# A change to a kernel

A Trainium2 kernel in raw Bass. Each change is traced through the code before it is run; then its result is given, and at the end why.

## The inputs

The reference program's inputs, by name, type and shape:

~~~text
x: float32 [4, 256, 256]
fside_BxSxS_0: float32 [4, 256, 256]
cond_512: float32 [4, 64]
L0_cond_w: float32 [256]
L0_cond_u: float32 [256]
L0_attn_W: float32 [256, 256]
L0_attn_g1: float32 [16]
L0_attn_g2: float32 [16]
L0_attn_g3: float32 [16]
L0_cond2_w: float32 [256]
L0_cond2_u: float32 [256]
L0_ffn_weight: bfloat16 [256, 256]
L0_ffn_bias: bfloat16 [256]
L1_cond_w: float32 [256]
L1_cond_u: float32 [256]
L1_attn_w_q: float32 [256, 256]
L1_attn_w_k: float32 [256, 256]
L1_attn_w_v: float32 [256, 256]
L1_attn_w_o: float32 [256, 256]
L1_cond2_w: float32 [256]
L1_cond2_u: float32 [256]
L1_ffn_w1: float32 [1024, 256]
L1_ffn_w2: float32 [256, 1024]
~~~

## The kernel

This version passes the check below. Parts that the changes do not touch are left out, as marked.

~~~python
from contextlib import ExitStack
import numpy as np
import concourse.bass as bass
from concourse import mybir
ALU = mybir.AluOpType
ACT = mybir.ActivationFunctionType
AX = mybir.AxisListType.X
F32 = mybir.dt.float32
BF16 = mybir.dt.bfloat16
F16 = mybir.dt.float16
UP = 1024.0
FP8 = mybir.dt.float8e4
P = 128
B, T, C = 4, 256, 256
HALF = C // P
TT = T // P
SEG = HALF * T
N = B * SEG
H, D = 16, 16
SLOT = 32
CH = 4
PAIRS = H // 2
LAYERS = 4
HID = 4 * C
EXP30 = float(np.exp(np.float32(30.0)))
ROUND = 12582912.0
EPS_RMS = float(np.finfo(np.float32).eps)
EPS_Q8 = 1e-6
EPS_BIT = 1e-5
BLOCKED = -1e30
QSCALE = float(D) ** -0.5
LOADS = ["ld_k0", "ld_k1", "ld_k2", "ld_k3", "ld_x0", "ld_x1", "ld_x2", "ld_x3", "ld_vec", "ld_cond",
         "ld_ident", "ld_gains", "ld_gcol", "ld_attn0", "ld_ffn0", "ld_attn1", "ld_rope", "ld_w1", "ld_w2"]
STEPS = [
# ... lines 35 to 38 left out
    "tanh_done", "a_done", "x_done",
    "proj0_done", "sq0_done", "ss0_done", "rs0_done", "k0_done", "v0_done", "ktr0_done", "kT0_done", "qT0_done",
    "gains_done", "ln_bias","qk0_done", "e0_done", "sums_done", "pv0_done", "y0_done", "ytr0_done", "yT0_done",
    "out0_done", "vcols_done", "rows0_done", "turned0_done",
    "amax_done", "w8max_done", "w8bc_done", "w8_done", "xmax_done", "xbc_done", "xq8_done", "ffn0_done", "y8_done",
    "qkproj_done", "vproj_done", "v_ones", "rope_done", "qkp_done", "padq_done", "v1_done", "qtr_done", "qTb_done", "ktr_done",
    "kT1_done", "kTb_done", "mx_mm_done", "negmax_done", "qre_done", "qT1_done", "s1_done", "e1_done",
    "pv1_done", "rows1_done", "turned1_done", "y1_done", "ytr1_done", "yT1_done", "out1_done",
    "wabs_done", "wsum_done", "wscale_done", "wround_done", "wq_done", "tok_done", "x3_done", "xqb_done",
    "xqtr_done", "xqT_done", "hid_done", "relu_done", "rowscale_done", "sqr_done", "hq_done", "hqtr_done",
    "hqT_done", "ffn1_done", "res_done", "stored0", "stored1",
]
def build(nc, xT_d, kT_d, vec_d, cond_d, gains_d, gcol_d, attn0_d, ffn0_d, bias0_d, attn1_d, w1_d, w2_d,
          ident_d, rope_d, out_d):
    ctx = ExitStack()
    with ctx:
        def sb(name, shape, dt=F32):
            return ctx.enter_context(nc.sbuf_tensor(name, shape, dt))
        S = {n: ctx.enter_context(nc.semaphore(n)) for n in LOADS + STEPS}
        xT = sb("xT", [P, N])
        kT = sb("kT", [P, N])
        sg = sb("sg", [P, N])
        ek = sb("ek", [P, N])
        vf = sb("vf", [P, N])
        ekv = sb("ekv", [P, N])
        G = [sb(f"G{l}", [P, N]) for l in range(LAYERS)]
        RING = 3
        DT = [sb(f"DT{i}", [P, SEG + 8]) for i in range(2)]
        mid = sb("mid", [P, RING, 2, SEG])
        fwd = sb("fwd", [P, RING, 2, SEG])
        bwd = sb("bwd", [P, RING, 2, SEG])
        halfs = sb("halfs", [P, 2 * CH * T])
# ... lines 71 to 79 left out
        ident = sb("ident", [P, P])
        identb = sb("identb", [P, P], BF16)
        ones = sb("ones", [P, P])
# ... lines 83 to 97 left out
        TP = [sb(f"TP{i}", [P, CH, T]) for i in range(4)]
        E = sb("E", [P, 4, 2, 2 * T])
        vt = sb("vt", [P, 3, TT * H, 2 * D])
# ... lines 101 to 111 left out
        wsc = cond[:, 2, 16:24]
# ... lines 113 to 119 left out
        kT1 = [TP[0], TP[1], TP[2]]
        bfv = halfs[:].bitcast(BF16).rearrange("p (n c t) -> p n c t", n=4, c=CH)
        qTb = [bfv[:, 0], bfv[:, 1]]
        kTb = [bfv[:, 2], bfv[:, 3]]
# ... lines 124 to 144 stand in the diff
        hqT = [kT[:, HID + i * HID // 2:HID + (i + 1) * HID // 2].bitcast(BF16) for i in range(2)]
        PS = ctx.enter_context(nc.psum_tensor("PS", [P, 4, 512], F32))
        PM = ctx.enter_context(nc.psum_tensor("PM", [P, 2, 512], F32))
        PO = ctx.enter_context(nc.psum_tensor("PO", [P, 2, 512], F32))
        def seg(b, lo=0, n=SEG):
            return slice(b * SEG + lo, b * SEG + lo + n)
        def wkv_at(n):
# ... lines 152 to 164 stand in the diff
            return vt[:, buf, row, :]
# ... lines 166 to 175 stand in the diff
        RELU = (25, 27, 31, 33, 37, 38, 43, 43)
        HIDDEN_Q = (28, 28, 34, 34, 39, 39, 44, 44)
# ... lines 178 to 187 left out
        TURN_X = (20, 28, 34, 41)
        XQT = (21, 29, 35, 41)
# ... lines 190 to 195 stand in the diff
            return 2 if t < 4 else 2 * (t % 2)
        block = ctx.enter_context(nc.Block())
        @block.sync
        def _(sp):
            for b in range(B):
                sp.dma_start(kT[:, seg(b)], kT_d[:, seg(b)]).then_inc(S[f"ld_k{b}"], 16)
                if b == 0:
                    sp.dma_start(cond[:], cond_d.partition_broadcast(P)).then_inc(S["ld_cond"], 16)
                    sp.dma_start(vec[:], vec_d).then_inc(S["ld_vec"], 16)
            for b in range(B):
                sp.dma_start(xT[:, seg(b)], xT_d[:, seg(b)]).then_inc(S[f"ld_x{b}"], 16)
            sp.dma_start(w0[:], attn0_d).then_inc(S["ld_attn0"], 16)
            sp.dma_start(ident[:], ident_d).then_inc(S["ld_ident"], 16)
            sp.dma_start(gains[:], gains_d.partition_broadcast(P)).then_inc(S["ld_gains"], 16)
            sp.dma_start(gcol[:], gcol_d).then_inc(S["ld_gcol"], 16)
# ... lines 211 to 222 stand in the diff
            for i in range(2):
                sp.wait_ge(S[f"stored{i}"], 16 * B * TT // 2)
        @block.gpsimd
        def _(pool):
            count = [0]
            def link(ins):
                count[0] += 1
                ins.then_inc(S["pool_chain"], 1)
                pool.wait_ge(S["pool_chain"], count[0])
            def wkv(n):
# ... lines 233 to 242 stand in the diff
                    pool.wait_ge(S["pv0_done"], CH * (b - 1))
                nc.gpsimd.tensor_tensor(vt[:, b % 2, :, 0:D], kp[:, b % 2, 0:TT * H, 0:D],
                                        gains[:, 2, None, :].broadcast_to([P, TT * H, D]),
                                        ALU.mult).then_inc(S["v0_done"], 1)
            nc.gpsimd.memset(lnmin[:], 2.0 ** -60).then_inc(S["ln_bias"], 1)
            nc.gpsimd.memset(epsc[:], EPS_RMS).then_inc(S["pads_set"], 1)
            for i in range(2):
                nc.gpsimd.memset(DT[i][:, 0:SEG + 1:T], 0.0).then_inc(S["decay_edge"], 1)
            pool.wait_ge(S["cond_tanh"], 1)
            nc.gpsimd.tensor_scalar(fb[:], cth[:], 0.05, 0.45, ALU.mult, ALU.add).then_inc(S["decay_ready"], 1)
# ... lines 253 to 273 left out
            nc.gpsimd.memset(vt[:, :, :, D:2 * D], 1.0).then_inc(S["v_ones"], 1)
# ... lines 275 to 277 left out
            for u in range(TT):
                at = D + 1 + u
                link(nc.gpsimd.memset(kp[half[1], :, TT * H + u * H:TT * H + (u + 1) * H, at:at + 1], BLOCKED))
# ... lines 281 to 293 stand in the diff
            nc.scalar.preload_act_table_set("exp_and_others")
            def tanh(s, b):
                if s == 0:
                    act.wait_ge(S[f"ld_x{b}"], 16)
                else:
                    act.wait_ge(S["x_done"], B * (s - 1) + b + 1)
# ... lines 300 to 303 left out
                if s == 3:
                    act.wait_ge(S["vproj_done"], b + 1)
# ... lines 306 to 317 stand in the diff
                if n >= 2:
                    act.wait_ge(S["scan_done"], 4 * (n - 1))
                nc.scalar.activation(DT[n % 2][:, 0:SEG].rearrange("p (h t) -> p h t", t=T)[:, :, 1:T],
                                     dec[:, l, b, :, None].broadcast_to([P, HALF, T - 1]),
                                     ACT.Copy).then_inc(S["prep_done"], 1)
            def wkv(n):
                l, b, r = wkv_at(n)
                if n < EARLY:
                    act.wait_ge(S["den_early"], n + 1)
                else:
                    act.wait_ge(S[f"back_added{r}"], added(n))
                nc.scalar.activation(fwd[:, r, 0], fwd[:, r, 0], ACT.Ln, bias=lnmin[:]).then_inc(S["ln_done"], 1)
                act.wait_ge(S["ln_done"], n + 1)
                nc.scalar.activation(fwd[:, r, 0], fwd[:, r, 0], ACT.Exp, scale=-1.0).then_inc(S["rec_done"], 1)
# ... lines 332 to 363 left out
            def kT_copy(b):
# ... lines 365 to 368 left out
                nc.scalar.activation(khigh[b % 2], rows, ACT.Copy).then_inc(S["kT0_done"], 1)
                nc.scalar.activation(qhigh[b % 2], rows, ACT.Copy, scale=gq[:]).then_inc(S["kT0_done"], 1)
            def yT_copy(b, turned, used, done):
# ... lines 372 to 374 left out
                nc.scalar.activation(yT[:], PM[:, 1, :].rearrange("p (h t) -> p h t", h=HALF),
                                     ACT.Copy).then_inc(S[done], 1)
            def rows_copy(q, ready, used, done):
                act.wait_ge(S[ready], q + 1)
# ... lines 379 to 390 stand in the diff
                    prepare(n)
                if p < B * PAIRS:
# ... lines 393 to 395 left out
                    if p % 2 == 0:
                        nc.scalar.activation(E[:, p % 4], PS[:, 2 * (p % 2):2 * (p % 2) + 2, :], ACT.Exp,
                                             bias=negc[:], scale=escale[:]).then_inc(S["e0_done"], 1)
                    else:
# ... lines 400 to 402 left out
                        for i in range(2):
                            for v in range(TT):
                                nc.scalar.activation(E[:, p % 4, i, v * T:(v + 1) * T], PS[:, 2 + i, v * T:(v + 1) * T],
                                                     ACT.Exp, bias=negc[:], scale=escale[:],
                                                     accum_out=rsum[:, q % 2, 2 + i, v:v + 1]).then_inc(S["e0_done"], 1)
# ... lines 408 to 419 left out
            for b in range(B):
                act.wait_ge(S["ffn0_done"], b + 1)
                nc.scalar.activation(y8[:, b], PS[:, b, :], ACT.Copy, scale=sc8[:, 5:6]).then_inc(S["y8_done"], 1)
# ... lines 423 to 435 stand in the diff
                    act.wait_ge(S["ffn1_done"], t - 1)
                nc.scalar.activation(hqT[t % 2], PO[:, 0, :].bitcast(BF16), ACT.Copy,
                                     bias=-128.0).then_inc(S["hqT_done"], 1)
            def square(t):
# ... lines 440 to 444 left out
                nc.scalar.activation(hsq[t], hrelu[t], ACT.Square).then_inc(S["sqr_done"], 1)
            def x3_copy(b):
                act.wait_ge(S["tok_done"], b + 1)
                nc.scalar.activation(x3tok[b], PM[:, 1, :].rearrange("p (u c) -> p u c", u=TT),
                                     ACT.Copy).then_inc(S["x3_done"], 1)
            for p in SLOTS1:
# ... lines 451 to 461 stand in the diff
                    x3_copy(bb)
                if p >= B * PAIRS:
                    for t in due(HQT, p):
# ... lines 465 to 467 left out
                if 0 <= p < B * PAIRS:
                    if p >= 4:
                        act.wait_ge(S["pv1_done"], (p - 4) // 2 + 1)
                    for i in range(2):
                        act.wait_ge(S["s1_done"], 2 * p + i + 1)
                        nc.scalar.activation(E[:, p % 4, i, 0:384], PS[:, i, 0:384], ACT.Exp,
                                             scale=QSCALE).then_inc(S["e1_done"], 1)
                if p % 2 == 0 and 0 <= p // 2 - 2 < B * CH:
                    rows_copy(p // 2 - 2, "pv1_done", "turned1_done", "rows1_done")
                for bb in due(AT_V, p):
                    if bb == 0:
                        act.wait_ge(S["pv0_done"], B * CH)
# ... lines 480 to 492 stand in the diff
                    if bb >= 3:
# ... lines 494 to 502 stand in the diff
                    act.wait_ge(S["qre_done"], bb + 1)
                    if bb >= 2:
# ... lines 505 to 512 stand in the diff
            def link(ins):
                count[0] += 1
                ins.then_inc(S["dve_chain"], 1)
                dve.wait_ge(S["dve_chain"], count[0])
            def gate(n):
# ... lines 518 to 521 left out
                nc.vector.scalar_tensor_tensor(G[l][:, seg(b)], fwd[:, r, 0], 1e8, fwd[:, r, 1], ALU.min,
                                               ALU.mult).then_inc(S["gate_ready"], 1)
            def inputs(n):
                l, b, r = wkv_at(n)
                if l == 0:
                    dve.wait_ge(S["ek_raw"], b + 1)
                    dve.wait_ge(S["decay_ready"], 1)
                    link(nc.vector.tensor_scalar(vf[:, seg(b)], kT[:, seg(b)], fb[:, b:b + 1], None, ALU.mult))
                    link(nc.vector.tensor_scalar(ek[:, seg(b)], ek[:, seg(b)], EXP30, None, ALU.min))
# ... lines 531 to 540 stand in the diff
            def ahead(n, i):
                l, b, r = wkv_at(n)
                src = (ek, ekv)[i]
                nc.vector.tensor_tensor_scan(fwd[:, r, i], DT[n % 2][:, 0:SEG], src[:, seg(b)], 0.0, ALU.mult,
                                             ALU.add).then_inc(S["scan_done"], 1)
# ... lines 546 to 567 stand in the diff
                dve.wait_ge(S["tanh_done"], B * s + b + 1)
                dve.wait_ge(S["gate_ready"], B * s + b + 1)
                nc.vector.scalar_tensor_tensor(sg[:, seg(b)], sg[:, seg(b)], 1.0, G[s][:, seg(b)], ALU.add,
                                               ALU.mult).then_inc(S["a_done"], 1)
            def normed(b):
                dve.wait_ge(S["sq0_done"], b + 1)
                nc.vector.tensor_reduce(ss[:], sq.rearrange("p (h d) -> p h d", d=D), AX, ALU.add).then_inc(S["ss0_done"], 1)
                dve.wait_ge(S["rs0_done"], 2 * b + 2)
                dve.wait_ge(S["pads_set"], 3)
# ... lines 577 to 594 left out
                nc.vector.tensor_tensor(xT[:, seg(b)], PM[:, 1, :], xT[:, seg(b)], ALU.add).then_inc(S["x_done"], 1)
# ... lines 596 to 616 left out
            nc.vector.tensor_scalar(gains[:, 2], gains[:, 2], 1 / UP, None, ALU.mult).then_inc(S["gains_done"], 1)
# ... lines 618 to 621 left out
            summed(1, 0, "den_early")
            ahead(1, 1)
            behind(1, 1)
# ... lines 625 to 630 stand in the diff
                ins = nc.vector.tensor_reduce(rsum[:, q % 2, 0:2, :],
                                              E[:, p % 4].rearrange("p i (v t) -> p i v t", v=TT), AX, ALU.add)
                ins.then_inc(S["sums_done"], 1)
            def v_over_sums(q):
# ... lines 635 to 641 left out
                nc.vector.tensor_tensor(rows[:, :, :, D:2 * D], rows[:, :, :, 0:D],
                                        rrec[:, q % 4].rearrange("p g v -> p v g")[:, :, :, None]
                                        .broadcast_to([P, TT, 4, D]), ALU.mult).then_inc(S["vcols_done"], 1)
            def group_out(q):
# ... lines 646 to 655 left out
                nc.vector.tensor_tensor(ytok[:, :, c * 64:(c + 1) * 64].rearrange("p u (g d) -> p u g d", g=4),
                                        rows[:, :, :, D:2 * D], ytmp[:], ALU.add).then_inc(S["y0_done"], 1)
# ... lines 658 to 661 left out
            def weight8():
                dve.wait_ge(S["w8bc_done"], 1)
                link(nc.vector.tensor_reduce(sc8[:, 2:3], PM[:, 0, 0:P], AX, ALU.max))
                link(nc.vector.tensor_scalar(sc8[:, 2:3], sc8[:, 2:3], EPS_Q8, None, ALU.max))
                link(nc.vector.reciprocal(sc8[:, 6:7], sc8[:, 2:3]))
                nc.vector.tensor_scalar(w8q[:], w8[:], sc8[:, 6:7], None, ALU.mult,
# ... lines 668 to 673 stand in the diff
                    weight8()
# ... lines 675 to 682 left out
                if j == 0 and b + 1 < B:
                    gated(0, b + 1)
                if j == 2 and b + 1 < B:
                    normed(b + 1)
                if j == 0 and b >= 2:
# ... lines 688 to 694 stand in the diff
                    link(nc.vector.tensor_copy(identb[:], ident[:]))
                    nc.vector.tensor_reduce(sc8[:, 0:1], w8[:].rearrange("p h c -> p (h c)"), AX, ALU.max,
                                            apply_absolute_value=True).then_inc(S["w8max_done"], 1)
            gated_max(B - 1)
            nc.vector.tensor_reduce(sc8[:, 1:2], pm[:], AX, ALU.max).then_inc(S["xmax_done"], 1)
# ... lines 700 to 704 left out
            for b in range(B):
                nc.vector.tensor_scalar(xq8[:, seg(b)], sg[:, seg(b)], sc8[:, 7:8], None,
                                        ALU.mult, saturate=False).then_inc(S["xq8_done"], 1)
            for b in range(B):
                dve.wait_ge(S["y8_done"], b + 1)
# ... lines 710 to 712 left out
                nc.vector.tensor_tensor(xT[:, seg(b)], xT[:, seg(b)], y8[:, b], ALU.add).then_inc(S["x_done"], 1)
# ... lines 714 to 735 left out
            def negmax(n):
                b, j = divmod(n, PAIRS)
                dve.wait_ge(S["mx_mm_done"], n + 1)
                if j == 0:
                    dve.wait_ge(S["qtr_done"], b + 1)
# ... lines 741 to 744 left out
            def heads_out(q):
# ... lines 746 to 748 left out
                link(nc.vector.reciprocal(rrec[:, q % 4].rearrange("p g u -> p u g"), rows[:, :, :, D]))
                if b >= 1 and c == 0:
                    dve.wait_ge(S["ytr1_done"], b)
                nc.vector.tensor_tensor(ytok[:, :, c * 64:(c + 1) * 64].rearrange("p u (g d) -> p u g d", g=4),
# ... lines 753 to 774 stand in the diff
                    dve.wait_ge(S["xqtr_done"], b - 1)
                dve.wait_ge(S["tok_done"], b + 1)
                a = PM[:, 0, :].rearrange("p (u c) -> p u c", u=TT)
                link(nc.vector.tensor_reduce(f[:, 0], a, AX, ALU.max, apply_absolute_value=True))
                link(nc.vector.tensor_scalar(f[:, 1], f[:, 0], EPS_BIT, None, ALU.max))
# ... lines 780 to 788 stand in the diff
            def xqT_copy(b):
                dve.wait_ge(S["xqtr_done"], b + 1)
                nc.vector.tensor_copy(xqT[b].rearrange("p u k t -> p (u k t)"),
                                      PM[:, 0, 0:SEG // 2].bitcast(BF16)).then_inc(S["xqT_done"], 1)
            def relu(t):
# ... lines 794 to 801 left out
                nc.vector.tensor_scalar(hrelu[t], PS[:, at0:at0 + 2, :], 0.0, None, ALU.max,
                                        ALU.max, accum_out=f[:, 6, u:u + 1]).then_inc(S["relu_done"], 1)
# ... lines 804 to 812 left out
            def hidden_q(t):
# ... lines 814 to 817 left out
                nc.vector.tensor_scalar(hqb[t % 4], hsq[t], fs[:, b, 10, u:u + 1], 128.0, ALU.mult,
                                        ALU.add).then_inc(S["hq_done"], 1)
            def final(t):
                b, u = divmod(t, TT)
                dve.wait_ge(S["ffn1_done"], t + 1)
                dve.wait_ge(S["x3_done"], b + 1)
                if t >= 2:
# ... lines 825 to 833 stand in the diff
                    residual("out1_done", bb + 1, 2, bb)
                for bb in due(GATED3, p):
                    gated(3, bb)
# ... lines 837 to 846 left out
                for t in due(HIDDEN_Q, p):
# ... lines 848 to 873 stand in the diff
                pe.wait_ge(S["a_done"], b + 1)
                if b == 0:
                    pe.wait_ge(S["ld_attn0"], 16)
                else:
                    pe.wait_ge(S["qT0_done"], 2 * b)
                for u in range(TT):
                    for k in range(HALF):
# ... lines 881 to 894 stand in the diff
                c = j // 2
                if j == 0:
                    pe.wait_ge(S["qT0_done"], 2 * b + 2)
# ... lines 898 to 932 left out
            def project_out(w, ready, n, done):
# ... lines 934 to 938 left out
                ins.then_inc(S[done], 1)
            def heat(bank, n):
                for _ in range(n):
                    nc.tensor.matmul(bank, identb[:], identb[:, None, :].broadcast_to([P, 4, P]), start=True, stop=True)
            project0(0)
            pe.wait_ge(S["ld_ident"], 16)
            turn(0, 0, "ktr0_done", [("k0_done", 1)])
            for p in range(SLOTS0):
# ... lines 947 to 952 stand in the diff
                    values0((p - 3) // 2)
# ... lines 954 to 961 left out
                if p == (B - 1) * PAIRS:
                    pe.wait_ge(S["qT0_done"], 2 * B)
# ... lines 964 to 979 left out
            heat(PO[:, 0, :], 4)
            def project_qk(b):
                pe.wait_ge(S["a_done"], 2 * B + b + 1)
# ... lines 983 to 989 stand in the diff
                    for k in range(HALF):
                        ins = nc.tensor.matmul(PM[:, u, :], sg[:, seg(b, k * T + u * P, P)],
                                               w1a[:, k, 0:2, :].rearrange("p n c -> p (n c)"),
# ... lines 993 to 1002 stand in the diff
            def maxima(n):
                b, j = divmod(n, PAIRS)
                c = j // 2
# ... lines 1006 to 1013 stand in the diff
                if n < LEAD:
                    heat(PS[:, at0, :], 2)
                q, k = qTb[b % 2], kTb[b % 2]
# ... lines 1017 to 1023 left out
            def scores1(p):
                b, j = divmod(p, PAIRS)
# ... lines 1026 to 1033 stand in the diff
                for v in range(TT):
                    for i in range(2):
# ... lines 1036 to 1058 left out
            def token_rows(b):
# ... lines 1060 to 1066 left out
                for n, tile in enumerate((sg, xT)):
                    for u in range(TT):
                        for k in range(HALF):
                            at = u * C + k * P
                            ins = nc.tensor.transpose(PM[:, n, at:at + P], tile[:, seg(b, k * T + u * P, P)], ident[:])
                ins.then_inc(S["tok_done"], 1)
            def turn_x(b):
                pe.wait_ge(S["xqb_done"], b + 1)
                for u in range(TT):
                    for k in range(HALF):
                        at = (u * HALF + k) * P
# ... lines 1078 to 1120 left out
            for p in SLOTS1:
                b, j = p // PAIRS, p % PAIRS
                if 0 <= p < B * PAIRS:
# ... lines 1124 to 1135 stand in the diff
                    values1((p - 3) // 2)
                for bb in due(AT_QK, p):
                    project_qk(bb)
# ... lines 1139 to 1150 stand in the diff
                                             ("qT1_done", min(bb + 3, B))] + ([("x3_done", bb)] if bb >= 1 else []))
                for bb in due(PROJ_OUT1, p):
                    project_out(w1a[:, :, 3, :], "yT1_done", bb + 1, "out1_done")
                for bb in due(TOKENS, p):
# ... lines 1155 to 1172 left out
    both = np.stack([np.concatenate([cos, cos], 1), np.concatenate([-sin, sin], 1)], 1)
# ... lines 1174 to 1209 left out
~~~

## The check

Each version is built for the chip and then run in the instruction-level simulator with its race detector on. The run must end, and the outputs must be finite and agree with the reference within bounds. A version can fail by a data race, a semaphore race, a deadlock, NaN or inf, wrong values, a read of memory that it has not written, or a refusal by the build. The simulator fills memory that was never written with NaN and refuses most reads of bytes that still belong to an earlier tile. The race detector takes semaphore waits and drains, with what follows from them, as order. Queue order serves between TensorE's matmuls and transposes, except in the row-tile case below; on another engine it does not order a compute instruction's write after an earlier compute instruction's read, whatever the distance. It also counts as data races, when nothing orders them, two engines on one PSUM bank and 32-partition quadrant, reads included; two matmuls from different row tiles of one tiling mode into one bank and quadrant; and two Pool instructions in which different Q7 cores both read or both write the same 16 partitions, the cores being counted from each operand's start partition. A wait on an engine's compute instruction covers its earlier compute instructions. Most reads of SBUF or PSUM bytes last written under another tensor's name are refused, padding included.

## Change 1, to the kernel above

~~~diff
--- before.py
+++ after.py
@@ -124,21 +124,21 @@
         rot1 = [G[1][:, i * SEG:(i + 1) * SEG].rearrange("p (h d) -> p h d", d=D) for i in range(2)]
         rot2 = [G[1][:, (2 + i) * SEG:(3 + i) * SEG].rearrange("p (h d) -> p h d", d=D) for i in range(2)]
         w1a = G[0][:, :].rearrange("p (h n c) -> p h n c", h=HALF, n=4)
-        otile = mid[:, 2, 0, :].rearrange("p (i c) -> p i c", i=2)
+        otile = ek[:, 0:SEG].rearrange("p (i c) -> p i c", i=2)
         xq8 = E[:, 0, 0, :].bitcast(FP8)
         y8 = E[:, 1, :, :].rearrange("p r c -> p (r c)").bitcast(BF16).rearrange("p (b c) -> p b c", b=B)
-        w1f = ek[:, :]
-        w2f = ekv[:, :]
-        w1q = vf[:, 0:N // 2].bitcast(BF16)
-        w2q = vf[:, N // 2:N].bitcast(BF16)
+        w1f = G[3][:, :]
+        w2f = halfs[:, :]
+        w1q = mid[:, 2].rearrange("p n c -> p (n c)").bitcast(BF16)
+        w2q = bwd[:, 2].rearrange("p n c -> p (n c)").bitcast(BF16)
         x3tok = [G[2][:, i * SEG:(i + 1) * SEG].rearrange("p (u c) -> p u c", u=TT) for i in range(B)]
-        xrnd = [fwd[:, 0, i, :].rearrange("p (u c) -> p u c", u=TT) for i in range(2)]
-        xqb = [mid[:, 0, i, 0:SEG // 2].bitcast(BF16).rearrange("p (u c) -> p u c", u=TT) for i in range(2)]
-        xqT = [bwd[:, 0, i // 2, (i % 2) * SEG // 2:(i % 2 + 1) * SEG // 2].bitcast(BF16)
+        xrnd = G[1][:, 0:SEG].rearrange("p (u c) -> p u c", u=TT)
+        xqb = [G[1][:, (2 + i) * SEG // 2:(3 + i) * SEG // 2].bitcast(BF16).rearrange("p (u c) -> p u c", u=TT) for i in range(2)]
+        xqT = [G[1][:, (4 + i) * SEG // 2:(5 + i) * SEG // 2].bitcast(BF16)
                .rearrange("p (u k t) -> p u k t", u=TT, k=HALF) for i in range(B)]
         hrelu = [fwd[:, 1 + i % 2].rearrange("p n c -> p (n c)") for i in range(6)] \
-            + [bwd[:, 1 + i].rearrange("p n c -> p (n c)") for i in range(2)]
-        hsq = [bwd[:, 1 + i % 2].rearrange("p n c -> p (n c)") for i in range(4)] \
+            + [bwd[:, 1].rearrange("p n c -> p (n c)"), ekv[:, 0:HID]]
+        hsq = [vf[:, i % 2 * HID:(i % 2 + 1) * HID] for i in range(4)] \
             + [E[:, i].rearrange("p n c -> p (n c)") for i in range(4)]
         hqb = [kT[:, i * HID // 2:(i + 1) * HID // 2].bitcast(BF16) for i in range(2)] \
             + [TP[1][:, 2 * i:2 * i + 2, :].rearrange("p c t -> p (c t)").bitcast(BF16) for i in range(2)]
@@ -152,13 +152,22 @@
             return n // B, n % B, n % RING
         EARLY = 2
         WKV0 = {4 * i: EARLY + i for i in range(PAIRS)}
-        WKV1 = {-18: 10, -12: 11, -6: 12, -2: 13, 2: 14, 5: 15}
+        GATED2 = (None, None, -2, 7)
+        STEP1 = {10: (-17, -15, -15, -13, -4, -3),
+                 11: (-4, -2, -1, 1, 5, 6),
+                 12: (-1, 1, 2, 4, 9, 10),
+                 13: (4, 5, 6, 7, 11, 12),
+                 14: (5, 7, 8, 9, 13, 14),
+                 15: (8, 9, 10, 11, 15, 16)}
+        PREPARE1, INPUTS1, AHEAD1, BEHIND1, LN1, GATE1 = range(6)
         def steps0(p, lag):
             return [n for at, n in WKV0.items() if at + lag == p]
-        def steps1(p, lag):
-            return [n for at, n in WKV1.items() if at + lag == p]
+        def steps1(p, part):
+            return [n for n, at in STEP1.items() if at[part] == p]
         def exps(slots):
             return (slots + 1) // 2 + slots // 2 * 2 * TT
+        def pair_at(n):
+            return n % 2
         def added(n):
             return 16 * len([m for m in range(EARLY, n + 1) if m % RING == n % RING])
         def vt_col(buf, row):
@@ -166,10 +175,14 @@
         def head_rows(c, g):
             return 4 * c + g
         SLOTS0 = B * PAIRS + 9
-        AT_QK = (-16, -12, 0, 8)
-        AT_V = (-15, -11, 1, 9)
-        AT_Q = (-14, -10, 2, 10)
-        AT_K = (-13, -9, 3, 11)
+        WEIGHT_ABS = (1, 3)
+        WEIGHT_SUM = 5
+        WEIGHT_ROUND = (9, 17)
+        CLAMP = (6, 8)
+        AT_QK = (-16, -14, 0, 8)
+        AT_V = (-16, -14, 1, 9)
+        AT_Q = (-15, -9, 2, 10)
+        AT_K = (-15, -9, 3, 11)
         TILES = B * TT
         SLOTS1 = range(-2 * PAIRS, B * PAIRS + 17)
         HIDDEN = (24, 26, 30, 32, 35, 36, 42, 42)
@@ -190,6 +203,12 @@
         LEAD = 11
         def max_bank(n):
             return 2 if n >= LEAD or (LEAD - n) % 2 == 0 else 0
+        def v_bank(b):
+            return PO[:, 0, :] if b < 2 else PM[:, 0, :]
+        def q_banks(b):
+            return PS[:, 0:2] if b == 0 else PM[:]
+        def k_banks(b):
+            return PS[:, 2:4] if b == 0 else PM[:]
         def due(slots, p):
             return [i for i, at in enumerate(slots) if at == p]
         def hid_bank(t):
@@ -211,12 +230,10 @@
             sp.dma_start(w8[:], ffn0_d).then_inc(S["ld_ffn0"], 16)
             sp.dma_start(bias8[:], bias0_d).then_inc(S["ld_ffn0"], 16)
             sp.dma_start(rope[:], rope_d).then_inc(S["ld_rope"], 16)
+            sp.dma_start(w1f, w1_d).then_inc(S["ld_w1"], 16)
+            sp.dma_start(w2f, w2_d).then_inc(S["ld_w2"], 16)
             sp.wait_ge(S["a_done"], B)
             sp.dma_start(w1a, attn1_d).then_inc(S["ld_attn1"], 16)
-            sp.wait_ge(S["scan_done"], 4 * LAYERS * B)
-            sp.wait_ge(S["m_done"], LAYERS * B)
-            sp.dma_start(w1f, w1_d).then_inc(S["ld_w1"], 16)
-            sp.dma_start(w2f, w2_d).then_inc(S["ld_w2"], 16)
             for t in range(B * TT):
                 sp.wait_ge(S["res_done"], t + 1)
                 sp.dma_start(out_d[t * P:(t + 1) * P, :], otile[:, t % 2, :]).then_inc(S[f"stored{t % 2}"], 16)
@@ -233,10 +250,10 @@
                 l, b, r = wkv_at(n)
                 pool.wait_ge(S["mv_done"], n + 1)
                 pool.wait_ge(S["scan_done"], 4 * n + 2)
-                nc.gpsimd.dma_start(fwd[:, r], mid[:, r], accum_op=ALU.add).then_inc(S[f"mid_added{r}"], 16)
+                nc.gpsimd.dma_start(fwd[:, r], mid[:, pair_at(n)], accum_op=ALU.add).then_inc(S[f"mid_added{r}"], 16)
                 pool.wait_ge(S[f"mid_added{r}"], added(n))
                 pool.wait_ge(S["scan_done"], 4 * n + 4)
-                nc.gpsimd.dma_start(fwd[:, r], bwd[:, r], accum_op=ALU.add).then_inc(S[f"back_added{r}"], 16)
+                nc.gpsimd.dma_start(fwd[:, r], bwd[:, pair_at(n)], accum_op=ALU.add).then_inc(S[f"back_added{r}"], 16)
             def v_rows(b):
                 pool.wait_ge(S["k0_done"], b + 1)
                 if b >= 2:
@@ -281,13 +298,12 @@
                 link(nc.gpsimd.memset(kp[half[0], :, u * H:(u + 1) * H, at:at + 1], 1.0))
             for b in range(2):
                 nc.gpsimd.memset(kp[:, b, kq, D:D + 1], 0.0).then_inc(S["padq_done"], 1)
-            wkv(10)
             for p in SLOTS1:
                 if p + 3 in AT_QK[2:]:
                     b = AT_QK.index(p + 3)
                     pool.wait_ge(S["qre_done"], b - 1)
                     nc.gpsimd.memset(kp[:, b % 2, kq, D:D + 1], 0.0).then_inc(S["padq_done"], 1)
-                for n in steps1(p, 0):
+                for n in steps1(p, AHEAD1):
                     wkv(n)
         @block.scalar
         def _(act):
@@ -306,12 +322,12 @@
                 nc.scalar.activation(sg[:, seg(b)], xT[:, seg(b)], ACT.Tanh, scale=0.5).then_inc(S["tanh_done"], 1)
             def prepare(n):
                 l, b, r = wkv_at(n)
-                if RING <= n < RING + EARLY:
-                    act.wait_ge(S["den_early"], n - RING + 1)
-                elif n >= RING + EARLY:
-                    act.wait_ge(S[f"mid_added{r}"], added(n - RING))
+                if 2 <= n < 2 + EARLY:
+                    act.wait_ge(S["den_early"], n - 1)
+                elif n >= 2 + EARLY:
+                    act.wait_ge(S[f"mid_added{(n - 2) % RING}"], added(n - 2))
                 for h in range(HALF):
-                    nc.scalar.activation(mid[:, r, 0, h * T:(h + 1) * T], kT[:, seg(b, h * T, T)], ACT.Exp,
+                    nc.scalar.activation(mid[:, pair_at(n), 0, h * T:(h + 1) * T], kT[:, seg(b, h * T, T)], ACT.Exp,
                                          bias=vec[:, 1, l, h:h + 1]).then_inc(S["prep_done"], 1)
                 if n == 0:
                     act.wait_ge(S["decay_ready"], 1 + LAYERS)
@@ -379,12 +395,27 @@
                 if q >= 2:
                     act.wait_ge(S[used], q - 1)
                 nc.scalar.activation(yc[:, q % 2], PO[:, q % 2, 0:T], ACT.Copy).then_inc(S[done], 1)
+            def weight_abs(n):
+                act.wait_ge(S[f"ld_w{n + 1}"], 16)
+                nc.scalar.activation(G[2][:, :], (w1f, w2f)[n], ACT.Abs,
+                                     accum_out=wsc[:, n:n + 1]).then_inc(S["wabs_done"], 1)
+            def weight_round(n):
+                act.wait_ge(S["wscale_done"], 1)
+                w, q = ((w1f, w1q), (w2f, w2q))[n]
+                nc.scalar.activation(w, w, ACT.Copy, scale=wsc[:, 4 + n:5 + n],
+                                     bias=ROUND).then_inc(S["wround_done"], 1)
+                act.wait_ge(S["wround_done"], 2 * n + 1)
+                nc.scalar.activation(q, w, ACT.Copy, bias=-ROUND).then_inc(S["wround_done"], 1)
             rms(0)
             wkv(1)
             act.wait_ge(S["gains_done"], 1)
             kT_copy(0)
             for p in range(SLOTS0):
                 b, j = divmod(p, PAIRS)
+                for n in due(WEIGHT_ABS, p):
+                    weight_abs(n)
+                for n in due(WEIGHT_ROUND, p):
+                    weight_round(n)
                 for n in steps0(p, 6):
                     wkv(n)
                 for n in steps0(p, -1):
@@ -423,13 +454,8 @@
                 if b >= 1:
                     tanh(2, b - 1)
             tanh(2, B - 1)
-            prepare(min(WKV1.values()))
+            prepare(min(STEP1))
             nc.scalar.preload_act_table_set("natural_log_exp_and_others")
-            def weight_round(n):
-                act.wait_ge(S["wscale_done"], 1)
-                w = (w1f, w2f)[n]
-                nc.scalar.activation(w, w, ACT.Copy, scale=wsc[:, 4 + n:5 + n],
-                                     bias=ROUND).then_inc(S["wround_done"], 1)
             def hqT_copy(t):
                 act.wait_ge(S["hqtr_done"], t + 1)
                 if t >= 2:
@@ -451,11 +477,10 @@
                 b, j = p // PAIRS, p % PAIRS
                 for bb in due(PROJ_OUT1, p):
                     yT_copy(bb, "ytr1_done", "out1_done", "yT1_done")
-                for n in steps1(p, 6):
+                for n in steps1(p, LN1):
                     wkv(n)
-                for n in steps1(p, 3):
-                    if n + 1 < LAYERS * B:
-                        prepare(n + 1)
+                for n in steps1(p, PREPARE1):
+                    prepare(n)
                 for bb in due(RESIDUAL1, p):
                     tanh(3, bb)
                 for bb in due(QUANTISE, p):
@@ -480,13 +505,13 @@
                     act.wait_ge(S["vproj_done"], bb + 1)
                     if bb >= 3:
                         act.wait_ge(S["pv1_done"], CH * (bb - 2))
-                    nc.scalar.activation(vt[:, bb % 3, :, 0:D], PM[:, 0, :].rearrange("p (h d) -> p h d", d=D),
+                    nc.scalar.activation(vt[:, bb % 3, :, 0:D], v_bank(bb).rearrange("p (h d) -> p h d", d=D),
                                          ACT.Copy).then_inc(S["v1_done"], 1)
                 for bb in due(AT_Q, p):
                     act.wait_ge(S["qtr_done"], bb + 1)
                     if bb >= 2:
                         act.wait_ge(S["mx_mm_done"], PAIRS * (bb - 1))
-                    nc.scalar.activation(qTb[bb % 2], PM[:].rearrange("p k (c t) -> p (k c) t", t=T),
+                    nc.scalar.activation(qTb[bb % 2], q_banks(bb).rearrange("p k (c t) -> p (k c) t", t=T),
                                          ACT.Copy).then_inc(S["qTb_done"], 1)
                 for bb in due(AT_K, p):
                     act.wait_ge(S["ktr_done"], bb + 1)
@@ -494,9 +519,9 @@
                         act.wait_ge(S["s1_done"], 2 * PAIRS * (bb - 2))
                     if bb >= 2:
                         act.wait_ge(S["mx_mm_done"], PAIRS * (bb - 1))
-                    nc.scalar.activation(kTb[bb % 2], PM[:].rearrange("p k (c t) -> p (k c) t", t=T),
+                    nc.scalar.activation(kTb[bb % 2], k_banks(bb).rearrange("p k (c t) -> p (k c) t", t=T),
                                          ACT.Copy).then_inc(S["kTb_done"], 1)
-                    nc.scalar.activation(kT1[bb % 3][:], PM[:].rearrange("p k (c t) -> p (k c) t", t=T),
+                    nc.scalar.activation(kT1[bb % 3][:], k_banks(bb).rearrange("p k (c t) -> p (k c) t", t=T),
                                          ACT.Copy).then_inc(S["kT1_done"], 1)
                 if j == 5 and 0 <= b + 1 < B:
                     bb = b + 1
@@ -505,8 +530,6 @@
                         act.wait_ge(S["s1_done"], 2 * PAIRS * (bb - 1))
                     nc.scalar.activation(qT1[bb % 2][:, :, :], PM[:].rearrange("p k (c t) -> p (k c) t", t=T),
                                          ACT.Copy).then_inc(S["qT1_done"], 1)
-                if p in (16, 18):
-                    weight_round((p - 16) // 2)
         @block.vector
         def _(dve):
             count = [0]
@@ -531,10 +554,11 @@
                     nc.vector.tensor_tensor(ekv[:, seg(b)], ek[:, seg(b)], vf[:, seg(b)],
                                             ALU.mult).then_inc(S["ekv_done"], 1)
                 dve.wait_ge(S["prep_done"], 3 * (n + 1))
-                nc.vector.scalar_tensor_tensor(mid[:, r, 0], mid[:, r, 0], EXP30, ek[:, seg(b)], ALU.min,
+                m = mid[:, pair_at(n)]
+                nc.vector.scalar_tensor_tensor(m[:, 0], m[:, 0], EXP30, ek[:, seg(b)], ALU.min,
                                                ALU.subtract).then_inc(S["m_done"], 1)
                 dve.wait_ge(S["m_done"], n + 1)
-                nc.vector.tensor_tensor(mid[:, r, 1], mid[:, r, 0], vf[:, seg(b)], ALU.mult).then_inc(S["mv_done"], 1)
+                nc.vector.tensor_tensor(m[:, 1], m[:, 0], vf[:, seg(b)], ALU.mult).then_inc(S["mv_done"], 1)
                 if n >= RING:
                     dve.wait_ge(S["gate_ready"], n + 1 - RING)
                 dve.wait_ge(S["ekv_done"], b + 1)
@@ -546,22 +570,24 @@
             def behind(n, i):
                 l, b, r = wkv_at(n)
                 src = (ek, ekv)[i]
-                nc.vector.tensor_tensor_scan(bwd[:, r, i][:, ::-1], DT[n % 2][:, 1:SEG + 1][:, ::-1],
+                if n >= 2 + EARLY:
+                    dve.wait_ge(S[f"back_added{(n - 2) % RING}"], added(n - 2))
+                nc.vector.tensor_tensor_scan(bwd[:, pair_at(n), i][:, ::-1], DT[n % 2][:, 1:SEG + 1][:, ::-1],
                                              src[:, seg(b)][:, ::-1], 0.0, ALU.mult,
                                              ALU.add).then_inc(S["scan_done"], 1)
             def summed(n, i, done):
                 r = n % RING
                 dve.wait_ge(S["scan_done"], 4 * n + 2 + 2 * i)
-                link(nc.vector.tensor_tensor(fwd[:, r, i], fwd[:, r, i], bwd[:, r, i], ALU.add))
+                link(nc.vector.tensor_tensor(fwd[:, r, i], fwd[:, r, i], bwd[:, pair_at(n), i], ALU.add))
                 dve.wait_ge(S["mv_done"], n + 1)
-                nc.vector.tensor_tensor(fwd[:, r, i], fwd[:, r, i], mid[:, r, i], ALU.add).then_inc(S[done], 1)
-            def wkv(steps, p):
-                for n in steps(p, 0):
+                nc.vector.tensor_tensor(fwd[:, r, i], fwd[:, r, i], mid[:, pair_at(n), i], ALU.add).then_inc(S[done], 1)
+            def wkv(p):
+                for n in steps0(p, 0):
                     inputs(n)
-                for n in steps(p, 1):
+                for n in steps0(p, 1):
                     for i in range(2):
                         ahead(n, i)
-                for n in steps(p, 2):
+                for n in steps0(p, 2):
                     for i in range(2):
                         behind(n, i)
             def gated(s, b):
@@ -625,6 +651,11 @@
             low_parts(0)
             summed(1, 1, "num_early")
             gate(1)
+            def weight_scale():
+                dve.wait_ge(S["wsum_done"], 1)
+                link(nc.vector.tensor_scalar(wsc[:, 2:4], PM[:, 1, 0:2], 1.0 / (HID * C), EPS_BIT, ALU.mult,
+                                             ALU.max))
+                nc.vector.reciprocal(wsc[:, 4:6], wsc[:, 2:4]).then_inc(S["wscale_done"], 1)
             def sums(p):
                 q = p // 2
                 dve.wait_ge(S["e0_done"], exps(p + 1))
@@ -668,6 +699,8 @@
                                         saturate=False).then_inc(S["w8_done"], 1)
             for p in range(SLOTS0):
                 b, j = divmod(p, PAIRS)
+                if p == WEIGHT_SUM + 1:
+                    weight_scale()
                 if j == 6 and b + 1 < B:
                     low_parts(b + 1)
                 if p == (B - 1) * PAIRS + 1:
@@ -688,7 +721,7 @@
                     residual("out0_done", b - 1, 0, b - 2)
                 for n in steps0(p, 7):
                     gate(n)
-                wkv(steps0, p)
+                wkv(p)
                 if p == 2:
                     dve.wait_ge(S["ld_ffn0"], 32)
                     dve.wait_ge(S["ld_ident"], 16)
@@ -753,22 +786,10 @@
                                         rows[:, :, :, 0:D],
                                         rrec[:, q % 4].rearrange("p g u -> p u g")[:, :, :, None]
                                         .broadcast_to([P, TT, 4, D]), ALU.mult).then_inc(S["y1_done"], 1)
-            def weight_abs():
-                dve.wait_ge(S["ld_w1"], 16)
-                link(nc.vector.tensor_reduce(wsc[:, 0:1], w1f, AX, ALU.add, apply_absolute_value=True))
-                dve.wait_ge(S["ld_w2"], 16)
-                nc.vector.tensor_reduce(wsc[:, 1:2], w2f, AX, ALU.add,
-                                        apply_absolute_value=True).then_inc(S["wabs_done"], 1)
-            def weight_scale():
-                dve.wait_ge(S["wsum_done"], 1)
-                link(nc.vector.tensor_scalar(wsc[:, 2:4], PM[:, 0, 0:2], 1.0 / (HID * C), EPS_BIT, ALU.mult,
-                                             ALU.max))
-                nc.vector.reciprocal(wsc[:, 4:6], wsc[:, 2:4]).then_inc(S["wscale_done"], 1)
             def weight_ternary(n):
-                w, q = ((w1f, w1q), (w2f, w2q))[n]
-                dve.wait_ge(S["wround_done"], n + 1)
-                link(nc.vector.tensor_scalar(q, w, -ROUND, 1.0, ALU.add, ALU.min))
-                nc.vector.tensor_scalar(q, q, -1.0, None, ALU.max).then_inc(S["wq_done"], 1)
+                q = (w1q, w2q)[n]
+                dve.wait_ge(S["wround_done"], 2 * (n + 1))
+                nc.vector.tensor_scalar(q, q, 1.0, -1.0, ALU.min, ALU.max).then_inc(S["wq_done"], 1)
             def quantise(b):
                 f = fs[:, b]
                 if b >= 2:
@@ -780,9 +801,9 @@
                 link(nc.vector.reciprocal(f[:, 2], f[:, 1]))
                 link(nc.vector.tensor_scalar(f[:, 3], f[:, 2], 127.0, None, ALU.mult))
                 for u in range(TT):
-                    link(nc.vector.tensor_scalar(xrnd[b % 2][:, u], a[:, u], f[:, 3, u:u + 1], ROUND, ALU.mult,
+                    link(nc.vector.tensor_scalar(xrnd[:, u], a[:, u], f[:, 3, u:u + 1], ROUND, ALU.mult,
                                                  ALU.add))
-                nc.vector.tensor_scalar(xqb[b % 2], xrnd[b % 2], -ROUND, 127.0, ALU.add,
+                nc.vector.tensor_scalar(xqb[b % 2], xrnd, -ROUND, 127.0, ALU.add,
                                         ALU.min).then_inc(S["xqb_done"], 1)
                 link(nc.vector.tensor_scalar(f[:, 4], f[:, 1], wsc[:, 2:3], 1.0 / 127.0, ALU.mult, ALU.mult))
                 link(nc.vector.tensor_tensor(f[:, 5], f[:, 4], f[:, 4], ALU.mult))
@@ -825,9 +846,6 @@
                     dve.wait_ge(S[f"stored{t % 2}"], 16 * (t // 2))
                 nc.vector.scalar_tensor_tensor(otile[:, t % 2], PO[:, 1, u * C:(u + 1) * C], fs[:, b, 11, u:u + 1], x3tok[b][:, u],
                                                ALU.mult, ALU.add).then_inc(S["res_done"], 1)
-            inputs(10)
-            for i in range(2):
-                ahead(10, i)
             for p in SLOTS1:
                 b, j = p // PAIRS, p % PAIRS
                 for bb in due(RESIDUAL1, p):
@@ -848,26 +866,29 @@
                     hidden_q(t)
                 for t in due(FINAL, p):
                     final(t)
-                if p in (-3, 5):
-                    gated(2, 2 + (p + 3) // PAIRS)
+                for bb in due(GATED2, p):
+                    gated(2, bb)
                 for bb in due(AT_QK, p):
                     if bb == 0:
                         dve.wait_ge(S["ld_rope"], 16)
                     for u in range(TT):
                         rotary(bb, u)
-                if p == 12:
-                    weight_abs()
-                if p == 15:
-                    weight_scale()
                 if 0 <= p + LEAD < B * PAIRS:
                     negmax(p + LEAD)
                 if p <= B * PAIRS and p % 2 == 0 and p >= 6:
                     heads_out(p // 2 - 3)
-                if p in (18, 20):
-                    weight_ternary((p - 18) // 2)
-                for n in steps1(p, 7):
+                for n in due(CLAMP, p):
+                    weight_ternary(n)
+                for n in steps1(p, GATE1):
                     gate(n)
-                wkv(steps1, p)
+                for n in steps1(p, INPUTS1):
+                    inputs(n)
+                for n in steps1(p, AHEAD1):
+                    for i in range(2):
+                        ahead(n, i)
+                for n in steps1(p, BEHIND1):
+                    for i in range(2):
+                        behind(n, i)
         @block.tensor
         def _(pe):
             def project0(b):
@@ -881,14 +902,14 @@
                         ins = nc.tensor.matmul(PM[:, 0, u * C:(u + 1) * C], sg[:, seg(b, k * T + u * P, P)],
                                                w0[:, 0, k, :], start=(k == 0), stop=(k == HALF - 1))
                 ins.then_inc(S["proj0_done"], 1)
-            def turn(b, first, done, wait):
+            def turn(b, first, done, wait, into=PM):
                 for s, n in wait:
                     pe.wait_ge(S[s], n)
                 for c in range(CH):
                     for u in range(TT):
                         src = kp[:, b % 2, first + u * H + 4 * c:first + u * H + 4 * c + 4, :]
                         at = (c % 2) * T + u * P
-                        ins = nc.tensor.transpose(PM[:, c // 2, at:at + P], src.rearrange("p g s -> p (g s)"), ident[:])
+                        ins = nc.tensor.transpose(into[:, c // 2, at:at + P], src.rearrange("p g s -> p (g s)"), ident[:])
                 ins.then_inc(S[done], 1)
             def scores0(p):
                 b, j = divmod(p, PAIRS)
@@ -947,6 +968,14 @@
                 b, j = divmod(p, PAIRS)
                 if p < B * PAIRS:
                     scores0(p)
+                if p == WEIGHT_SUM:
+                    pe.wait_ge(S["wabs_done"], 2)
+                    pe.wait_ge(S["pads_set"], 4)
+                    pe.wait_ge(S["qT0_done"], 2 * (b + 1))
+                    if b >= 2:
+                        pe.wait_ge(S["x_done"], b - 1)
+                    nc.tensor.matmul(PM[:, 1, 0:2], ones[:], wsc[:, 0:2], start=True, stop=True)\
+                        .then_inc(S["wsum_done"], 1)
                 if p % 2 == 1 and 0 <= (p - 5) // 2 < B * CH:
                     turn_rows((p - 5) // 2, "rows0_done", "turned0_done")
                 if p % 2 == 1 and 0 <= (p - 3) // 2 < B * CH:
@@ -983,7 +1012,7 @@
                 if b == 0:
                     pe.wait_ge(S["ld_attn1"], 16)
                 if b == 1:
-                    pe.wait_ge(S["kT1_done"], 1)
+                    pe.wait_ge(S["rope_done"], TT)
                 if b >= 2:
                     pe.wait_ge(S["qT1_done"], b - 1)
                 for u in range(TT):
@@ -993,10 +1022,13 @@
                                                start=(k == 0), stop=(k == HALF - 1))
                     ins.then_inc(S["qkproj_done"], 1)
             def project_v(b):
-                pe.wait_ge(S["rope_done"], TT * b + 1)
+                if b == 1:
+                    pe.wait_ge(S["v1_done"], 1)
+                if b >= 2:
+                    pe.wait_ge(S["rope_done"], TT * b + 1)
                 for u in range(TT):
                     for k in range(HALF):
-                        ins = nc.tensor.matmul(PM[:, 0, u * C:(u + 1) * C], sg[:, seg(b, k * T + u * P, P)],
+                        ins = nc.tensor.matmul(v_bank(b)[:, u * C:(u + 1) * C], sg[:, seg(b, k * T + u * P, P)],
                                                w1a[:, k, 2, :], start=(k == 0), stop=(k == HALF - 1))
                 ins.then_inc(S["vproj_done"], 1)
             ROWS = SLOT
@@ -1006,8 +1038,8 @@
                 if j == 0:
                     pe.wait_ge(S["kTb_done"], b + 1)
                     pe.wait_ge(S["qTb_done"], b + 1)
-                if n == 0:
-                    pe.wait_ge(S["y8_done"], B)
+                if n == 1:
+                    pe.wait_ge(S["kT1_done"], 1)
                 elif n >= 2:
                     pe.wait_ge(S["negmax_done"], 2 * (n if n > LEAD else n - 1))
                 at0 = max_bank(n)
@@ -1026,8 +1058,6 @@
                 c = j // 2
                 if j == 0:
                     pe.wait_ge(S["qT1_done"], b + 1)
-                if p == 0:
-                    pe.wait_ge(S["y8_done"], B)
                 if p == 0:
                     pe.wait_ge(S["negmax_done"], 2 * LEAD)
                 q, k = qT1[b % 2], kT1[b % 3]
@@ -1124,12 +1154,6 @@
                     scores1(p)
                 if 0 <= p + LEAD < B * PAIRS:
                     maxima(p + LEAD)
-                if p == 15:
-                    pe.wait_ge(S["wabs_done"], 1)
-                    pe.wait_ge(S["pads_set"], 4)
-                    pe.wait_ge(S["qT1_done"], B - 1)
-                    nc.tensor.matmul(PM[:, 0, 0:2], ones[:], wsc[:, 0:2], start=True, stop=True)\
-                        .then_inc(S["wsum_done"], 1)
                 if p % 2 == 1 and 0 <= (p - 5) // 2 < B * CH:
                     turn_rows((p - 5) // 2, "rows1_done", "turned1_done")
                 if p % 2 == 1 and 0 <= (p - 3) // 2 < B * CH:
@@ -1139,12 +1163,17 @@
                 for bb in due(AT_V, p):
                     project_v(bb)
                 for bb in due(AT_Q, p):
-                    turn(bb, 0, "qtr_done", [("qkp_done", 2 * TT * (bb + 1)), ("padq_done", bb + 1), ("v1_done", bb + 1)])
+                    if bb == 0:
+                        heat(PO[:, 1, :], 3)
+                        pe.wait_ge(S["y8_done"], B)
+                    turn(bb, 0, "qtr_done", [("qkp_done", 2 * TT * (bb + 1)), ("padq_done", bb + 1)]
+                         + ([("v1_done", bb + 1)] if bb >= 2 else []), q_banks(bb))
                 for bb in due(AT_K, p):
-                    turn(bb, TT * H, "ktr_done", [("qTb_done", bb + 1)])
+                    turn(bb, TT * H, "ktr_done", [("qTb_done", bb + 1)] if bb else [], k_banks(bb))
+                    if bb == 0:
+                        heat(PO[:, 1, :], 3)
                 if j == 5 and 0 <= b + 1 < B:
                     turn(b + 1, 0, "qre_done", [("negmax_done", 2 * PAIRS * (b + 2)), ("kT1_done", min(b + 3, B))]
-                         + ([("wscale_done", 1)] if b >= 2 else [])
                          + ([("x_done", 2 * B + b - 1), ("xqT_done", b - 1), ("x3_done", b - 1)] if b >= 2 else []))
                 for bb in due(TURN_Y1, p):
                     turn_y(bb, "ytr1_done", [("y1_done", CH * (bb + 1)), ("kT1_done", min(bb + 4, B)),
~~~

### Trace

1. Hunks in order.
- Views: `otile` moves to `ek`, `w1f` to G[3], `w2f` to `halfs`, `w1q`/`w2q` to `mid[:, 2]`/`bwd[:, 2]`. `xrnd` becomes one buffer, and it, `xqb` and `xqT` go to G[1]. One `hrelu` goes to `ekv`, and half of `hsq` to `vf`.
- Schedule: `STEP1` replaces `WKV1`. `pair_at`, GATED2, the WEIGHT_* and CLAMP slots appear, and AT_* move.
- `v_bank`, `q_banks`, `k_banks` use PO and PS for early batches.
- Sync: w1/w2 loads move early and drop the `scan_done`/`m_done` waits.
- Pool: `mid`/`bwd` are indexed by `n % 2`, and wkv(10) moves into the loop.
- Scalar: `prepare` waits on n - 2; `weight_abs` and `weight_round` run in the SLOTS0 loop; the turned rows are copied from new banks.
- Vector: `behind` gains a wait; `weight_scale` moves to SLOTS0 slot 6; `weight_ternary` becomes one clamp; steps split by part.
- Tensor: the sum matmul goes to SLOTS0 slot 5 in `PM[:, 1, 0:2]`; the old one and the `wscale_done` wait of the "qre_done" turn go; waits of `project_qk`, `project_v`, `maxima`, `scores1` change.

2. Sizes. N = 4 × 512 = 2048 fp32. `w1f = G[3][:, :]` holds 2048, and `halfs` is 2 × 4 × 256 = 2048. `w1q` is 2048 bf16 = 4096 bytes, and `mid[:, 2]` is 2 × 512 × 4 = 4096 bytes. In G[1], `xrnd` takes 0:512, `xqb` 512:1024, `xqT` 1024:2048. They fit without overlap.

3. Do the early weight loads meet live data? G[3] is next written with other data by `gate(12)` at phase-1 slot 10. The last read of `w1f` is `weight_round(0)` at SLOTS0 slot 9. `qTb` and `kTb` lie in `halfs` and are written by ScalarE in phase 1, behind PE's `y8_done` wait, which covers ScalarE's earlier reads. Any phase-0 use of `halfs` would stand in left-out lines, so that point stays unjudged. `w1q` in `mid[:, 2]` is free, because every `mid` index is now `pair_at(n)`, 0 or 1; the same holds for `bwd`.

4. Ring of two. For n = 4, `prepare` overwrites mid 0 after `mid_added2 >= added(2)`: n = 2, ring slot 2, 16 × 1. `added(2)` counts m = 2 only, so that closes. For n = 2 it waits `den_early >= 1`; summed(0, 0) has read mid row 0, and row 1 is written by VectorE's own `inputs(2)`. `den_early` cannot stand for summed(0, 1), yet `inputs(2)` sits behind `prep_done` and left-out preamble lines, so this is not decided. `behind(4)` waits `back_added2 >= 16`, matching the DMA of n = 2. For n = 15, `(n - 2) % 3` = 1, and step 13 is in ring slot 1.

5. STEP1 order. n = 10: inputs at -15, ahead -15, behind -13, ln -4, gate -3. n = 13: prepare 4, ahead 6, behind 7, ln 11, gate 12. Gate(13) at 12 follows the reciprocal at 11. n = 15 scans `ek`/`ekv` last at slot 11; HIDDEN starts at 24. `vf` is last read by `inputs(15)` at 9.

6. The moved sum. PE, slot 5 (b = 0):
`pe.wait_ge(S["qT0_done"], 2 * (b + 1))`, then `nc.tensor.matmul(PM[:, 1, 0:2], ones[:], wsc[:, 0:2], start=True, stop=True)` raising `wsum_done`.
VectorE, slot 6: `dve.wait_ge(S["wsum_done"], 1)`, then `tensor_scalar(wsc[:, 2:4], PM[:, 1, 0:2], ...)` and a reciprocal raising `wscale_done`.
The producer side holds: `wabs_done >= 2` comes from ScalarE slots 1 and 3. No cycle shows there: ScalarE's `weight_round(0)` waits only at slot 9.

7. Who writes PM bank 1 after the sum? The "ktr0_done" turn for batch 0 is `turn(0, 0, "ktr0_done", [("k0_done", 1)])`, and `turn` writes `into[:, c // 2, at:at + P]` with `into=PM`: c = 2 and 3 land in bank 1, with c = 2, u = 0 covering columns 0 to 127. Batch 1 needs the same turn before `low_parts(1)`, since scores0 waits `qT0_done >= 2 * b + 2` = 4 at slot 8. Its call is among left-out lines, so its place must be bounded.

8. Bounding it. VectorE's slot 6 reads
`if p == WEIGHT_SUM + 1: weight_scale()` and directly after it `if j == 6 and b + 1 < B: low_parts(b + 1)`.
`low_parts(1)` yields batch 1's low halves and needs its turned rows. Could turn(1) wait for a VectorE event later than the `weight_scale` read? Any event behind `low_parts(1)` would be a cycle. Between the two calls only `wscale_done` exists, besides the private `dve_chain` of the linked scaling. In the old version `wscale_done` was raised in phase 1, so an unchanged phase-0 line cannot wait on it; the diff adds no PE wait on it and removes the only printed one, `([("wscale_done", 1)] if b >= 2 else [])`. `weight_round` on ScalarE waits for it, but at slot 9, too late to reach turn(1).

9. The two possible places. If turn(1) is issued after the sum on PE, its waits (`k0_done` from normed(1) at slot 2 and the like) are already met, so it writes `PM[:, 1, 0:128]` on all partitions while VectorE may still be reading `PM[:, 1, 0:2]`. The Trainium skill's page on PSUM says a TensorE write and a VectorE read in one bank and quadrant collide, whatever the columns. If turn(1) is issued before the sum, `qT0_done >= 2` covers only low_parts(0), so the sum overwrites the turned rows while they are copied. Both places leave a pair in bank 1 unordered.

10. Does the PE queue help? It orders the sum against the transposes, both on TensorE. It does not order a transpose after VectorE's read; that takes a semaphore, and none is there.

11. Remaining places. The phase-1 "qtr_done" and "ktr_done" turns for b = 0 write PS banks 0 to 3; `pe.wait_ge(S["y8_done"], B)` stands before the first, so the ScalarE reads of PS are over. `maxima(1)` takes bank 2 or 0 by `max_bank`: LEAD - 0 = 11 is odd, so n = 0 uses bank 0, freed by `qTb_done`; n = 1 uses bank 2, freed by `kT1_done >= 1`. `project_v` for b = 0 writes PO bank 0 and b = 1 waits `v1_done`. `weight_ternary` clamps in place after `wround_done >= 2 * (n + 1)`, both operations legal on bf16 in SBUF.

12. Weighing. The pair in PM bank 1, `weight_scale`'s read against batch 1's transposes, has no order on any schedule, and it is met early, in phase 0. The doubts left in steps 3 and 4 rest on unseen lines and rank below it. Forecast: the race detector reports a data race on PSUM bank 1 of PM, before wrong values could show.

Verdict before the run: it fails with a data race (chance of passing: 10 in 100).

### Result

The version failed with a data race.

~~~text
PsumBankConflict: PSUM bank conflict (core 0): Activation READ(PM) and the earlier PE WRITE(PM) both use PSUM bank 5, partitions 0-31, and nothing orders them: the earlier instruction is PE instruction #81 and engine Activation is only synchronized with PE instructions through #80.
Prior Instruction I-2226 :  PE Matmult wait:S[qT0_done]>=2 out=[dt.float32@PM_set+512:[[1024, 128], [1, 2]]] in=[dt.float32@cond_set+144:[[256, 128], [1, 2]], dt.float32@ones_set:[[128, 128], [1, 128]]] start_tensor_calc=True stop_tensor_calc=True tile_size=(128, 128) tile_position=(0, 0)  update:S[wsum_done]++1
Current Instruction I-334 : ACT Activation wait:S[ktr0_done]>=2 out=[dt.float16@TP1_set+1024:[[2048, 128], [1, 1024]]] in=[dt.float32@PM_set:[[1024, 128], [1, 1024]], 0, 1, 0] func=ActivationFunctionType.Copy  update:S[kT0_done]++1
~~~

## Trying a fix

Step 9 of the trace names this fault as its second place: batch 1's turn stands before the sum. PE #81 is the sum matmul with `qT0_done >= 2`. The ScalarE read is batch 1's copy after `ktr0_done >= 2`, ordered only through #80. A repair needs `qT0_done >= 4`, with the sum after `low_parts(1)` at slot 6.

~~~diff
--- before.py
+++ after.py
@@ -177,5 +177,5 @@
         SLOTS0 = B * PAIRS + 9
         WEIGHT_ABS = (1, 3)
-        WEIGHT_SUM = 5
+        WEIGHT_SUM = 7
         WEIGHT_ROUND = (9, 17)
         CLAMP = (6, 8)
@@ -972,5 +972,5 @@
                     pe.wait_ge(S["wabs_done"], 2)
                     pe.wait_ge(S["pads_set"], 4)
-                    pe.wait_ge(S["qT0_done"], 2 * (b + 1))
+                    pe.wait_ge(S["qT0_done"], 2 * (b + 2))
                     if b >= 2:
                         pe.wait_ge(S["x_done"], b - 1)
~~~

At slot 7 the wait becomes 4, which `low_parts(1)` supplies at VectorE slot 6, before `weight_scale` at slot 8, so no cycle forms. `weight_round(0)` at slot 9 still follows. Batch 2's turn needs `normed(2)` at slot 10, after the scaling read. That `low_parts` also covers ScalarE's copy is likely, not printed. Hidden uses of `halfs`, or a fault in phase 1, remain the main risks. Chance of passing: 77 in 100.

The patched version deadlocked.

~~~text
DeadlockException: Deadlock detected!
simulate(): machine quiescent with 17 timeline(s) still parked — deadlock:
  Core 0: DVE waits for an instruction of its own.
  Core 0: DVE is stuck at I-1791 (EventSemaphore, just before kernel.py:575): gate_ready (Sem144) is 12 and must be >= 13. DVE I-1803 (TensorScalarPtr, kernel.py:545) would add 1, but comes 7 instructions after this wait, on the same engine; 3 more instructions would add to it.
  Core 0: SP is stuck at I-74 (DMACopy, kernel.py:239): res_done (Sem222) is 0 and must be >= 1. DVE I-2045 (TensorScalarPtr, kernel.py:847) would add 1, but comes 143 instructions after I-1791, where DVE is stuck; 7 more instructions would add to it.
  Core 0: ACT is stuck at I-800 (EventSemaphore, just before kernel.py:522): ktr_done (Sem188) is 3 and must be >= 4. PE I-3226 (Matmult, kernel.py:912) would add 1, but comes 23 instructions after I-3199, 
~~~

### A second try, on top of the first

The first fault is gone: the run is past the moved sum, and a deadlock that it hid now shows. VectorE is stuck with `gate_ready` at 12, needing 13. In the change's `STEP1`, `inputs(15)` stands at slot 9 and waits for `n + 1 - RING` = 13, while `gate(12)`, which supplies it, stands at slot 10 on the same engine. The wait sits before line 575, the scan of `behind(14)`, which follows `inputs(15)` in slot 9. The other engines wait behind VectorE; the message is cut after ACT. `inputs(15)` must come after `gate(12)`. At slot 10 it does, because gates precede inputs within a slot, and `ahead(15)` still follows. Steps 13 and 14 wait for gates at -3 and 6, before their inputs at 5 and 7, so only this entry slips.

~~~diff
--- before.py
+++ after.py
@@ -159,5 +159,5 @@
                  13: (4, 5, 6, 7, 11, 12),
                  14: (5, 7, 8, 9, 13, 14),
-                 15: (8, 9, 10, 11, 15, 16)}
+                 15: (8, 10, 10, 11, 15, 16)}
         PREPARE1, INPUTS1, AHEAD1, BEHIND1, LN1, GATE1 = range(6)
         def steps0(p, lag):
~~~

In slot 10 the order becomes `gate(12)`, `inputs(15)`, `ahead(15)`, so the count of 13 is there. `prepare(15)` at slot 8 and Pool's step at slot 10 still fit: neither the scan order nor the `mv_done` order changes. Step 10 already takes inputs and ahead in one slot. What remains is later: reuse of `ek`, `vf`, `ekv` and `bwd` from slot 24 on, behind waits that are partly unprinted, and the `GATED3` slots. Chance of passing: 77 in 100.

The patched version passed the check.

The pass confirms both patches together on the check; the patched version was not run on a chip, and none of the three hunks was tested alone in a passing run. Both faults are cured by real order. The sum and its scaling run two slots later than the change set them, with the sum's `qT0_done` wait raised to 4, and `inputs(15)` one slot later; the rest of the change stays. That `qT0_done` also covers ScalarE's copy rests on left-out lines, as the try said.

## Why change 1 failed

The rule, from the check and the Trainium skill's PSUM page: a TensorE write and a ScalarE read of one bank and quadrant must be ordered. Before the change, the sum stood in phase 1 in `PM[:, 0, 0:2]`, behind `qT1_done`. On a chip, an overlap raises `PSUM_COLLISION` and corrupts reads.

The second rule: a wait on an engine's own increment must follow it there. `WKV1` put `gate(12)` at 1, `inputs(15)` at 5.

The trace in hindsight. Step 9 decided the first fault, in its second branch: "`qT0_done >= 2` covers only low_parts(0), so the sum overwrites the turned rows while they are copied". Step 12 then ranked another pair first and is false: "`weight_scale`'s read against batch 1's transposes, has no order on any schedule". The transposes precede the sum, and `weight_scale` waits `wsum_done`, so that read follows them. The message settles what steps 7 to 9 had to bound.

Step 5 listed slots of `STEP1`, 9 for `inputs(15)` included, and step 3 gave 10 for `gate(12)`, but neither compared them with the `gate_ready` wait in `inputs`, and so the trace missed the deadlock. The doubts of steps 3 and 4 are not shown as faults: the patched version passed with the `halfs` view and the two-deep `mid` and `bwd` as the change made them.

To carry over. When a matmul that borrows a PSUM bank is moved to another slot, evaluate its wait count at that slot and compare it with every batch whose data may already be in the bank, counting readers on all engines. When a schedule table is rewritten, check each ring wait against the slot of the step that supplies its count.
